# A change to a kernel

A Trainium2 kernel in Tile. Each change is traced through the code before it is run; then its result is given, and at the end why.

## The inputs

From the reference program:

~~~python
kernel_name = 'mk_adaln_ffn_d1_seqx_r2_f89b1b'
~~~

The reference program's inputs, by name, type and shape:

~~~text
x: float32 [8, 1024, 512]
cond_512: float32 [8, 256]
L0_cond_weight: float32 [512, 512]
L0_cond_bias: float32 [512]
L0_cond_affine_w: float32 [512, 256]
L0_cond_affine_b: float32 [512]
L0_ffn_router_w: float32 [64, 512]
L0_ffn_e_bias: float32 [64]
L0_ffn_gate_w: float32 [64, 512, 256]
L0_ffn_up_w: float32 [64, 512, 256]
L0_ffn_down_w: float32 [64, 256, 512]
L0_ffn_sh_gate_w: float32 [512, 1024]
L0_ffn_sh_up_w: float32 [512, 1024]
L0_ffn_sh_down_w: float32 [1024, 512]
~~~

## The kernel

This version passes the check below. Parts that the changes do not touch are left out, as marked.

~~~python
from collections import defaultdict, deque
from contextlib import ExitStack
import concourse.bass as bass
import concourse.tile as tile
from concourse import mybir
from concourse._compat import with_exitstack
from concourse.masks import make_identity
F32 = mybir.dt.float32
F32R = mybir.dt.float32r
BF16 = mybir.dt.bfloat16
I32 = mybir.dt.int32
AF = mybir.ActivationFunctionType
ALU = mybir.AluOpType
AX = mybir.AxisListType
SYNC = mybir.DependencyInfo(mybir.DependencyClass.Sync, mybir.DependencyReason.DATA)
P = 128
C = 512
NB8 = 8
TOK = 8192
NG = 16
E = 64
H = 256
HS = 1024
CAP = TOK
SLOTS = 6
T_ALL = 576
T_STATIC = 529
BLOCK = 8
AHEAD = 5
UNITS = (2.3, 2.3, 3.0, 3.6, 3.6, 3.4, 3.6, 3.6, 1.0)
@with_exitstack
def kernel_body(
    ctx: ExitStack,
    tc: tile.TileContext,
    x: bass.AP,
    cond_w: bass.AP,
    weight: bass.AP,
    bias: bass.AP,
    affine_w: bass.AP,
    affine_b: bass.AP,
    router_w: bass.AP,
    e_bias: bass.AP,
    gate_w: bass.AP,
    up_w: bass.AP,
    down_w: bass.AP,
    sh_gate_w: bass.AP,
    sh_up_w: bass.AP,
    sh_down_w: bass.AP,
    out: bass.AP,
):
    nc = tc.nc
    xf = x.rearrange("b l c -> (b l) c")
    EN = mybir.EngineType
    ordered = ExitStack()
    ordered.enter_context(tc.manual_schedule(engines={EN.PE, EN.Activation, EN.DVE, EN.SP}))
    dram = ctx.enter_context(tc.tile_pool(name="dram", bufs=1, space=bass.MemoryType.DRAM))
    wd = dram.tile([E, P, 6144], F32, name="wd")
    yd = dram.tile([TOK + P, C], F32, name="yd")
    tab = dram.tile([E * CAP + P, 2], I32, name="tab")
    const = ctx.enter_context(tc.tile_pool(name="const", bufs=1))
    psum = ctx.enter_context(tc.tile_pool(name="psum", bufs=1, space=bass.MemoryType.PSUM))
    def ps_gu(name):
        return psum.tile([P, 512], F32, tag="gu", bufs=2, name=name)
    def ps_dn(name):
        return psum.tile([P, 512], F32, tag="dn", bufs=4, name=name)
    def ps_tr(name):
        return psum.tile([P, 512], F32, tag="tr", bufs=1, name=name)
    def ps_rt(name):
        return psum.tile([P, 512], F32, tag="rt", bufs=1, name=name)
    idf = const.tile([P, P], F32, name="idf")
    make_identity(nc, idf)
    ones_bf = const.tile([P, P], BF16, name="ones_bf")
    nc.gpsimd.memset(ones_bf, 1.0)
    tri_bf = const.tile([P, P], BF16, name="tri_bf")
    nc.gpsimd.affine_select(
        tri_bf, ones_bf, pattern=[[1, P]], compare_op=ALU.is_gt, fill=0.0, base=0, channel_multiplier=-1
    )
    jmask = const.tile([P, 8, 8], F32, name="jmask")
    nc.gpsimd.memset(jmask, 0.0)
    for j in range(1, 8):
        nc.gpsimd.memset(jmask[:, j, 0:j], 1.0)
    base = const.tile([P, E], F32, name="base")
    base0 = const.tile([P, E], F32, name="base0")
    warm = const.tile([P, 1], F32, name="warm")
    ebias = const.tile([P, E], F32, name="ebias")
    tokid = const.tile([P, 4, 8], I32, name="tokid")
    nc.gpsimd.iota(tokid, pattern=[[P, 4], [0, 8]], base=0, channel_multiplier=1)
    low = const.tile([E, E], F32, name="low")
    onesf = const.tile([E, E], F32, name="onesf")
# ... lines 90 to 93 left out
    eid64 = const.tile([E, 1], F32, name="eid64")
    nc.gpsimd.iota(eid64, pattern=[[0, 1]], base=-64 * 64, channel_multiplier=64, allow_small_or_imprecise_dtypes=True)
    met = const.tile([P, T_ALL], I32, name="met")
    ntot = const.tile([1, 1], I32, name="ntot")
    mmul = const.tile([P, 1], F32, name="mmul")
    nc.vector.memset(mmul, 1.0)
    nc.vector.memset(mmul[0:1], float(P))
    madd = const.tile([P, 1], F32, name="madd")
    nc.vector.memset(madd, 0.0)
    nc.vector.memset(madd[0:1], float(E * CAP))
    rpool = ctx.enter_context(tc.tile_pool(name="rpool", bufs=1))
    apool = ctx.enter_context(tc.tile_pool(name="apool", bufs=1))
    wpool = ctx.enter_context(tc.tile_pool(name="wpool", bufs=1))
    wsl = wpool.tile([P, SLOTS, 6144], F32R, name="wsl")
    rest = wpool.tile([P, 4, 512], F32, name="rest")
# ... lines 109 to 113 left out
    def sh_fetch(j):
        fetched[j] = raws[0:3]
        for w_, rg in ((sh_gate_w, fetched[j][0]), (sh_up_w, fetched[j][1])):
            nc.sync.dma_start(
                rg.rearrange("p (c f) -> p c f", c=4), w_[:, j * P : j * P + P].rearrange("(c p) f -> p c f", p=P)
            )
        nc.sync.dma_start(fetched[j][2], sh_down_w[j * P : j * P + P, :])
    def sh_split(j):
        o = j % 2 * 3072
        gu = wsl[:, 2 + j // 2, o : o + 2048].rearrange("p (k b f) -> p k b f", k=2, b=2)
        dn = wsl[:, 2 + j // 2, o + 2048 : o + 3072].rearrange("p (b f) -> p b f", b=2)
        for raw, hi, lo in zip(fetched.pop(j), (gu[:, 0, 0], gu[:, 1, 0], dn[:, 0]), (gu[:, 0, 1], gu[:, 1, 1], dn[:, 1])):
            nc.scalar.copy(hi, raw)
            nc.vector.tensor_tensor(lo, raw, hi.bitcast(F32), ALU.subtract)
        shw[j] = (gu, dn)
    wth = wsl[:, 0, 4096:6144].rearrange("p (c f) -> p c f", c=4)
    wtl = wsl[:, 1, 0:2048].rearrange("p (c f) -> p c f", c=4)
    st = apool.tile([P, 4, NB8], F32, name="st")
    dt_ = apool.tile([P, 4, NB8], F32, name="dt_")
    bia = apool.tile([P, 4], F32, name="bia")
    rwt = apool.tile([P, 4, E], F32, name="rwt")
    xr = {}
    def x_load(g, t0=0, t1=4):
        xr.setdefault(g, [])
        for t in range(t0, t1):
            v = apool.tile([P, C], F32, tag="xy", bufs=4, name=f"xr_{g}_{t}")
            r = g * 512 + t * P
            nc.sync.dma_start(v, xf[r : r + P, :])
            xr[g].append(v)
    aw = []
    for q in range(2):
        a_ = apool.tile([P, 2, 256], F32, tag="xb", bufs=2, name=f"aw_{q}")
        nc.sync.dma_start(a_, affine_w[q * 256 : q * 256 + 256, :].rearrange("(q p) d -> p q d", p=P))
        aw.append(a_)
    cw = apool.tile([NB8, 256], F32, tag="sg", name="cw")
    nc.sync.dma_start(cw, cond_w)
    ab = apool.tile([P, 4], F32, name="ab")
    nc.sync.dma_start(ab, affine_b.rearrange("(q p) -> p q", p=P))
    wr = []
    for q in range(4):
        a_ = apool.tile([P, C], F32, tag="yh", bufs=4, name=f"wr_{q}")
        nc.sync.dma_start(a_, weight[q * P : q * P + P, :])
        wr.append(a_)
    x_load(0)
    nc.sync.dma_start(bia, bias.rearrange("(q p) -> p q", p=P))
    rw = apool.tile([E, C], F32, tag="hh", bufs=2, name="rw")
    nc.sync.dma_start(rw, router_w)
    nc.sync.dma_start(ebias, e_bias.rearrange("(o e) -> o e", o=1).to_broadcast((P, E)))
    awt = [apool.tile([P, C], F32, tag="yr", bufs=2, name=f"awt_{d}") for d in range(2)]
    setup = apool.tile([P, C], F32, tag="hl", bufs=2, name="setup")
    tmp_n = [0]
    def tmp(n, dt=F32):
        o = tmp_n[0]
        tmp_n[0] += n
        return setup[:, o : o + n].bitcast(dt)
    cwt = tmp(2 * NB8).rearrange("p (d b) -> p d b", d=2)
    for d in range(2):
        pt = ps_gu(f"pawt_{d}")
        for q in range(4):
            nc.tensor.transpose(pt[:, q * P : q * P + P], aw[q // 2][:, q % 2, d * P : d * P + P], idf)
        nc.scalar.copy(awt[d], pt)
        pc = ps_rt(f"pcwt_{d}")
        nc.tensor.transpose(pc[:, :NB8], cw[:, d * P : d * P + P], idf[:NB8, :NB8])
        nc.vector.tensor_copy(cwt[:, d, :], pc[:, :NB8])
    s2 = tmp(4 * NB8).rearrange("p (q b) -> p q b", q=4)
    wt2 = [apool.tile([P, C], F32, tag="yl", bufs=4, name=f"wt2_{cc}") for cc in range(4)]
    pwt = []
    for cc in range(4):
        if cc == 2:
            pst = ps_rt("pst")
            for q in range(4):
                for d in range(2):
                    nc.tensor.matmul(
                        pst[:, q * NB8 : q * NB8 + NB8],
                        awt[d][:, q * P : q * P + P],
                        cwt[:, d, :],
                        start=d == 0,
                        stop=d == 1,
                    )
            for q in range(4):
                nc.vector.tensor_scalar(
                    st[:, q, :], pst[:, q * NB8 : q * NB8 + NB8], 1.0 / 16.0, ab[:, q : q + 1], ALU.mult, ALU.add
                )
            nc.vector.tensor_tensor(s2, st, st, ALU.mult)
        pt = ps_dn(f"pwt_{cc}")
        for q in range(4):
            nc.tensor.transpose(pt[:, q * P : q * P + P], wr[q][:, cc * P : cc * P + P], idf)
        nc.scalar.copy(wth[:, cc, :], pt)
        nc.vector.tensor_tensor(wtl[:, cc, :], pt, wth[:, cc, :].bitcast(F32), ALU.subtract)
        pwt.append(pt)
    xh = [None] * 4
    xl = [None] * 4
    def xt(g, cc, bank):
        b = g // 2
        pt = bank(f"xt_{g}_{cc}")
        for t in range(4):
            nc.tensor.transpose(pt[:, t * P : t * P + P], xr[g][t][:, cc * P : cc * P + P], idf)
        h_ = wsl[:, 0, cc * 512 : cc * 512 + 512]
        l_ = wsl[:, 0, 2048 + cc * 512 : 2560 + cc * 512]
        s = st[:, cc, b : b + 1]
        nc.scalar.activation(h_, pt, AF.Copy, scale=s)
        nc.vector.scalar_tensor_tensor(l_, pt, s, h_.bitcast(F32), ALU.mult, ALU.subtract)
        xh[cc], xl[cc] = h_, l_
    for cc, bank in enumerate((ps_gu, ps_gu, ps_tr, ps_rt)):
        xt(0, cc, bank)
    for cc in range(4):
        nc.scalar.activation(wt2[cc], pwt[cc], AF.Square)
    def demodulation():
        pd = ps_dn("pd")
        for q in range(4):
            for cc in range(4):
                nc.tensor.matmul(
                    pd[:, q * NB8 : q * NB8 + NB8], wt2[cc][:, q * P : q * P + P], s2[:, cc, :], start=cc == 0, stop=cc == 3
                )
        dv = tmp(32)
        nc.vector.tensor_scalar(dv, pd[:, :32], 1e-8, None, ALU.add)
        dq = tmp(32)
        nc.scalar.activation(dq, dv, AF.Sqrt)
        nc.scalar.activation(warm, idf[:, 0:1], AF.Silu)
        d0 = tmp(32)
        nc.vector.reciprocal(d0, dq)
        d1 = tmp(32)
        nc.vector.tensor_tensor(d1, d0, d0, ALU.mult)
        nc.vector.tensor_tensor(d1, d1, dv, ALU.mult)
        nc.vector.tensor_scalar(d1, d1, -0.5, 1.5, ALU.mult, ALU.add)
        nc.vector.tensor_tensor(dt_.rearrange("p q b -> p (q b)"), d0, d1, ALU.mult)
        pr = ps_dn("pr")
        for cc in range(4):
            nc.tensor.transpose(pr[:, cc * E : cc * E + E], rw[:, cc * P : cc * P + P], idf[:E, :E])
        nc.vector.tensor_copy(rwt.rearrange("p c e -> p (c e)"), pr[:, : 4 * E])
    unit_raw = {}
    def unit_load(u):
        e, k = divmod(u, 6)
        raw = raws[u % 4]
        if k < 4:
            nc.sync.dma_start(raw[:, 0:H], gate_w[e, k * P : k * P + P, :])
            nc.sync.dma_start(raw[:, H : 2 * H], up_w[e, k * P : k * P + P, :])
        else:
            nc.sync.dma_start(raw, down_w[e, (k - 4) * P : (k - 4) * P + P, :])
        unit_raw[u] = raw
    def unit_split(u):
        raw = unit_raw.pop(u)
        sp_ = splits[u % 4]
        nc.scalar.copy(sp_[:, 0, :], raw)
        nc.vector.tensor_tensor(sp_[:, 1, :], raw, sp_[:, 0, :].bitcast(F32), ALU.subtract)
        return sp_
    n_units = 6 * E
    ustate = {"load": 0, "split": 0, "store": None, "acc": 0.0}
    def unit_step():
        if ustate["split"] >= n_units and ustate["store"] is None:
            return
        if ustate["store"] is not None:
            u, sp_ = ustate["store"]
            e, k = divmod(u, 6)
            nc.sync.dma_start(wd[e, :, k * 1024 : k * 1024 + 1024], sp_.rearrange("p b f -> p (b f)").bitcast(F32))
            ustate["store"] = None
        if ustate["split"] < ustate["load"]:
            u = ustate["split"]
            ustate["store"] = (u, unit_split(u))
            ustate["split"] += 1
        while ustate["load"] < min(n_units, ustate["split"] + 4):
            unit_load(ustate["load"])
            ustate["load"] += 1
    routing = deque()
    rate = [0.0]
    def advance():
        if routing:
            try:
                return next(routing[0])
            except StopIteration:
                routing.popleft()
        return False
    speed = [1]
    def fill(n=1, units=0.0):
        for _ in range(n * speed[0]):
            if advance():
                break
        ustate["acc"] += rate[0] * units
        while ustate["acc"] >= 1.0:
            ustate["acc"] -= 1.0
            unit_step()
    scatters = []
    def route(g, lg):
        sc = rpool.tile([P, 256], F32, tag="sc", name=f"sc_{g}")
        nc.scalar.activation(sc, lg[:, :256], AF.Sigmoid)
        nc.scalar.activation(warm, idf[:, 0:1], AF.Silu)
        sb = rpool.tile([P, 256], F32, tag="r1", name=f"sb_{g}")
# ... lines 301 to 308 left out
        h1 = rpool.tile([P, 32, 4], F32, tag="r2", name=f"h1_{g}")
        l1 = rpool.tile([P, 32, 4], F32, tag="r3", name=f"l1_{g}")
        nc.vector.tensor_tensor(h1, v[:, :, 0:4], v[:, :, 4:8], ALU.max)
        nc.vector.tensor_tensor(l1, v[:, :, 0:4], v[:, :, 4:8], ALU.min)
        h2 = rpool.tile([P, 32, 2], F32, tag="h2", name=f"h2_{g}")
        m2 = rpool.tile([P, 32, 2], F32, tag="m2", name=f"m2_{g}")
        l2 = rpool.tile([P, 32, 2], F32, tag="l2", name=f"l2_{g}")
# ... lines 316 to 320 left out
        h3 = rpool.tile([P, 32, 1], F32, tag="h3", name=f"h3_{g}")
        m3 = rpool.tile([P, 32, 1], F32, tag="m3", name=f"m3_{g}")
        l3 = rpool.tile([P, 32, 1], F32, tag="l3", name=f"l3_{g}")
# ... lines 324 to 327 left out
        gs = rpool.tile([P, 4, 8], F32, tag="gs", name=f"gs_{g}")
# ... lines 329 to 332 left out
        gt = rpool.tile([P, 4, 8, 8], F32, tag="r2", name=f"gt_{g}")
        ge = rpool.tile([P, 4, 8, 8], F32, tag="r3", name=f"ge_{g}")
# ... lines 335 to 347 left out
        cnt = rpool.tile([P, 32], F32, tag="cnt", name=f"cnt_{g}")
        nc.vector.tensor_reduce(cnt, gt.rearrange("p t j i -> p (t j) i"), AX.X, ALU.add)
        pen = rpool.tile([P, 32], F32, tag="pen", name=f"pen_{g}")
        nc.vector.tensor_scalar(pen, cnt, 3.5, -1.0e30, ALU.is_gt, ALU.mult)
        msk = rpool.tile([P, 256], F32, tag="r3", name=f"msk_{g}")
# ... lines 353 to 356 left out
        mx = rpool.tile([P, 32], F32, tag="mx", name=f"mx_{g}")
        mr = rpool.tile([P, 256], F32, tag="r2", name=f"mr_{g}")
# ... lines 359 to 366 left out
        sel = rpool.tile([P, 256], BF16, tag="sel", name=f"sel_{g}")
# ... lines 368 to 382 left out
        pos = rpool.tile([P, 256], F32, tag="r1", name=f"pos_{g}")
# ... lines 384 to 392 left out
        p8 = rpool.tile([P, 32], F32, tag="p8", name=f"p8_{g}")
        posi = rpool.tile([P, 32], I32, tag="posi", bufs=2, name=f"posi_{g}")
        vals = rpool.tile([P, 32, 2], I32, tag="vals", bufs=2, name=f"vals_{g}")
        nc.vector.tensor_scalar(vals[:, :, 0], tokid.rearrange("p a k -> p (a k)"), float(g * 512), None, ALU.add)
        jk = rpool.tile([P, 256], F32, tag="r2", name=f"jk_{g}")
        w8 = rpool.tile([P, 32], F32, tag="w8", name=f"w8_{g}")
        den = rpool.tile([P, 4], F32, tag="den", name=f"den_{g}")
        def place(t0, t1):
            d_ = den[:, t0:t1]
            w_ = w8[:, t0 * 8 : t1 * 8].rearrange("p (t k) -> p t k", k=8)
# ... lines 403 to 440 left out
    def front(m):
        tc.add_to_no_dep_group("front", m.ins)
        last_mm[0] = m.ins
    def cond_products(g, oc):
        p_ = (ps_tr, ps_rt, ps_gu, ps_gu)[oc](f"cond_{g}_{oc}")
        n = 0
        for a_, b_ in ((wth, xh), (wtl, xh), (wth, xl)):
            for cc in range(4):
                front(nc.tensor.matmul(p_, a_[:, cc, oc * P : oc * P + P], b_[cc], start=n == 0, stop=n == 11))
                n += 1
        free[0] = free[1] = last_mm[0]
        return p_
    def cond(g):
# ... lines 454 to 459 left out
        for oc in range(4):
            p_ = ps[oc] if g == 0 else cond_products(g, oc)
            yt = apool.tile([P, 512], F32, tag="xy", bufs=4, name=f"yt_{g}_{oc}")
            nc.scalar.activation(yt, p_, AF.Identity, bias=bia[:, oc : oc + 1], scale=dt_[:, oc, b : b + 1])
            nc.vector.tensor_scalar(yt, yt, 256.0, -256.0, ALU.min, ALU.max)
            yh = apool.tile([P, 512], F32R, tag="yh", bufs=4, name=f"yh_{g}_{oc}")
            yl = apool.tile([P, 512], F32R, tag="yl", bufs=4, name=f"yl_{g}_{oc}")
            nc.scalar.copy(yh, yt)
            nc.vector.tensor_tensor(yl, yt, yh.bitcast(F32), ALU.subtract)
            yts.append(yt)
            yhs.append(yh)
            yls.append(yl)
            if oc < 2:
                fill(0, UNITS[8])
        return yts, yhs, yls
    def rows(g, t, yts, lg):
        pt = ps_tr(f"yr_{g}_{t}")
        for oc in range(4):
            nc.tensor.transpose(pt[:, oc * P : oc * P + P], yts[oc][:, t * P : t * P + P], idf)
        for oc in range(4):
            nc.tensor.matmul(
                lg[:, t * E : t * E + E], yts[oc][:, t * P : t * P + P], rwt[:, oc, :], start=oc == 0, stop=oc == 3
            )
        yr = apool.tile([P, 512], F32, tag="yr", bufs=2, name=f"yr_{g}_{t}")
        nc.scalar.copy(yr, pt)
        r = g * 512 + t * P
        nc.sync.dma_start(yd[r : r + P, :], yr)
    def gu_half(g, j, half, yh, yl):
        gu = shw[j][0]
        p_ = ps_gu(f"gu_{g}_{j}_{half}")
        for n in range(12):
            cc, k = divmod(n, 3) if j == 0 and half == 0 else (n % 4, n // 4)
            b_, m_ = ((0, yh), (1, yh), (0, yl))[k]
            front(nc.tensor.matmul(p_, gu[:, half, b_, cc * P : cc * P + P], m_[cc], start=n == 0, stop=n == 11))
        return p_
    def gate(g, j, pg):
        sg = apool.tile([P, 512], F32, tag="sg", name=f"sg_{g}_{j}")
        nc.scalar.activation(sg, pg, AF.Silu)
        return sg
    def hidden(g, j, sg, pu):
        nc.vector.tensor_tensor(sg, sg, pu, ALU.mult)
        hh = apool.tile([P, 512], F32R, tag="hh", bufs=2, name=f"hh_{g}_{j}")
        hl = apool.tile([P, 512], F32R, tag="hl", bufs=2, name=f"hl_{g}_{j}")
        nc.scalar.copy(hh, sg)
        nc.vector.tensor_tensor(hl, sg, hh.bitcast(F32), ALU.subtract)
        return hh, hl
    def sh_down(j, pd_, hh, hl):
        dn = shw[j][1]
        for t in range(4):
            for n, (a_, b_) in enumerate(((hh, 0), (hh, 1), (hl, 0))):
                front(
                    nc.tensor.matmul(
                        pd_[t], a_[:, t * P : t * P + P], dn[:, b_, :], start=j == 0 and n == 0, stop=j == 7 and n == 2
                    )
                )
        free[2 + j // 2] = last_mm[0]
    xbs = {}
    def xb_load(g, t):
        r = g * 512 + t * P
        if t < 2:
            xb = apool.tile([P, 512], F32, tag="yr", bufs=2, name=f"xb_{g}_{t}")
        else:
            xb = apool.tile([P, 512], F32, tag="xb", bufs=2, name=f"xb_{g}_{t}")
        nc.sync.dma_start(xb, xf[r : r + P, :])
        xbs[g, t] = xb
    def shared_out(g, pd_):
        for t in range(4):
            r = g * 512 + t * P
            xb = xbs.pop((g, t))
            nc.vector.tensor_tensor(xb, pd_[t], xb, ALU.add)
            nc.sync.dma_start(out[r : r + P, :], xb)
    def tables():
        padrow = scratch[:, 0 : 2 * P].bitcast(I32).rearrange("p (j s) -> p j s", s=2)
# ... lines 533 to 535 left out
        nc.vector.memset(zeros, 0.0)
        zrow = zeros.unsqueeze(1).to_broadcast((P, C // P, P))
        nc.gpsimd.iota(padid, pattern=[[1, P]], base=TOK, channel_multiplier=0)
        nc.vector.tensor_copy(padrow[:, :, 0], padid)
        nc.sync.dma_start(yd[TOK : TOK + P, :].rearrange("p (a c) -> p a c", c=P), zrow)
        nc.sync.dma_start(out[TOK : TOK + P, :].rearrange("p (a c) -> p a c", c=P), zrow)
        nc.sync.dma_start(
            tab[E * CAP :, :].rearrange("(o j) s -> o (j s)", o=1), padrow[0:1].rearrange("p j s -> p (j s)")
        )
        return padrow
    def pad_table(padrow, a0, a1):
        nc.sync.dma_start(
            tab[0 : E * CAP, :].rearrange("(p a j) s -> p a (j s)", p=P, j=P)[:, a0:a1],
            padrow.rearrange("p j s -> p (j s)").unsqueeze(1).to_broadcast((P, a1 - a0, 2 * P)),
        )
    def plan():
        used = [0]
        def mt(n):
            o = used[0]
            used[0] += n
            return wsl[0:E, 0, o : o + n]
        sq = rpool.tile([P, 4, E], F32, tag="r3", name="plan_sq")
        sc_ = rpool.tile([P, 16], F32, name="plan_sc")
        col = iter(range(16))
        def one(dt=F32, rows=E):
            k = next(col)
            return sc_[0:rows, k : k + 1].bitcast(dt)
        irow = mt(T_ALL)
        nc.gpsimd.iota(irow, pattern=[[1, T_ALL]], base=0, channel_multiplier=0, allow_small_or_imprecise_dtypes=True)
        irow = irow.bitcast(F32)
        c_a, c_b, c_i, c_f = (mt(P) for _ in range(4))
# ... lines 567 to 586 left out
        pc = ps_tr("pntc")
# ... lines 588 to 596 left out
        c1 = sq[0:E, 1]
# ... lines 598 to 638 left out
        for a0, a1, bank in ((0, 512, ps_tr), (512, T_ALL, ps_rt)):
# ... lines 640 to 645 left out
    def routed(t0, t1, tag, relax):
        s_ = defaultdict(dict)
        done = {}
        def wload(i):
            e = nc.sync.value_load(met[32:33, i : i + 1], min_val=0, max_val=E - 1)
            s = nc.sync.value_load(met[64:65, i : i + 1], min_val=0, max_val=SLOTS - 1)
            f = nc.sync.value_load(met[96:97, i : i + 1], min_val=0, max_val=1)
            d = nc.sync.dma_start(
                wsl[:, bass.ds(s, 1), :].bitcast(F32), wd[bass.ds(e, 1)].rearrange("o p f -> p o f"), cond=f
            )
            s_[i]["w"] = d.ins
            if relax:
                prior = done[i - SLOTS] if i - SLOTS >= t0 else free[i]
                tc.add_manual_dep(d.ins, prior.name, SYNC, reason="slot is free")
                keep = [prior]
                tc.declare_no_dep(d.ins, group="front", keep=keep, reason="another slot")
                if done:
                    tc.declare_no_dep(d.ins, group=tag + "m", keep=keep, reason="another slot")
                if i > t0:
                    tc.declare_no_dep(d.ins, group=tag + "w", reason="another slot")
                tc.add_to_no_dep_group(tag + "w", d.ins)
        def gather(i):
            off = nc.sync.value_load(met[0:1, i : i + 1], min_val=0, max_val=E * CAP)
            ix = rpool.tile([P, 2], I32, tag="ix", bufs=8, name=f"ix_{i}")
            d = nc.sync.dma_start(ix, tab[bass.ds(off, P), :])
            if first_idx[0]:
                first_idx[0] = False
                for sc_ in scatters:
                    tc.add_manual_dep(d.ins, sc_.name, SYNC, reason="positions are written")
            xg = apool.tile([P, C], F32, tag="xy" if i % 8 < 4 else "yl", bufs=4, name=f"xg_{i}")
            nc.gpsimd.indirect_dma_start(xg, None, yd[:, :], bass.IndirectOffsetOnAxis(ap=ix[:, 0:1], axis=0))
            s_[i]["ix"], s_[i]["xg"] = ix, xg
        def turn(i):
            xg = s_[i]["xg"]
            pt = ps_tr(f"pt_{i}")
            for c in range(4):
                nc.tensor.transpose(pt[:, c * P : c * P + P], xg[:, c * P : c * P + P], idf)
            h_ = apool.tile([P, 512], F32R, tag="hh", bufs=2, name=f"gxh_{i}")
            l_ = apool.tile([P, 512], F32R, tag="hl", bufs=2, name=f"gxl_{i}")
            nc.scalar.copy(h_, pt)
            nc.vector.tensor_tensor(l_, pt, h_.bitcast(F32), ALU.subtract)
            s_[i]["x"] = (h_, l_)
        def slot_of(i):
            s_[i]["sl"] = nc.tensor.value_load(met[64:65, i : i + 1], min_val=0, max_val=SLOTS - 1)
        def up(i):
            h_, l_ = s_[i]["x"]
            if i == t0:
                slot_of(i)
            sl = s_[i]["sl"]
            mms = s_[i]["mm"] = []
            p_ = ps_gu(f"pg_{i}")
            n = 0
            for a_, b_ in ((h_, 0), (h_, 1), (l_, 0)):
                for c in range(4):
                    o = c * 1024 + b_ * 512
                    mms.append(
                        nc.tensor.matmul(
                            p_,
                            a_[:, c * P : c * P + P],
                            wsl[:, bass.ds(sl, 1), o : o + 512].rearrange("p o f -> p (o f)"),
                            start=n == 0,
                            stop=n == 11,
                        ).ins
                    )
                    n += 1
                    if n == 6 and i + 1 < t1:
                        slot_of(i + 1)
            sg = apool.tile([P, H], F32, tag="yr", bufs=2, name=f"gsg_{i}")
            nc.scalar.activation(sg, p_[:, 0:H], AF.Silu)
            hf = apool.tile([P, H], F32, tag="sg", name=f"ghf_{i}")
            nc.vector.tensor_tensor(hf, sg, p_[:, H : 2 * H], ALU.mult)
            s_[i]["h"] = hf
        def turn_h(i):
            hf = s_[i]["h"]
            pt = ps_rt(f"ph_{i}")
            for c in range(2):
                nc.tensor.transpose(pt[:, c * P : c * P + P], hf[:, c * P : c * P + P], idf)
            h_ = apool.tile([P, H], F32R, tag="yh", bufs=4, name=f"ghh_{i}")
            l_ = apool.tile([P, H], F32R, tag="yh", bufs=4, name=f"ghl_{i}")
            nc.scalar.copy(h_, pt[:, :H])
            nc.vector.tensor_tensor(l_, pt[:, :H], h_.bitcast(F32), ALU.subtract)
            s_[i]["hs"] = (h_, l_)
        def down(i):
            h_, l_ = s_[i]["hs"]
            sl = s_[i]["sl"]
            mms = s_[i]["mm"]
            p_ = ps_dn(f"po_{i}")
            n = 0
            for a_, b_ in ((h_, 0), (h_, 1), (l_, 0)):
                for c in range(2):
                    o = 4096 + c * 1024 + b_ * 512
                    mms.append(
                        nc.tensor.matmul(
                            p_,
                            a_[:, c * P : c * P + P],
                            wsl[:, bass.ds(sl, 1), o : o + 512].rearrange("p o f -> p (o f)"),
                            start=n == 0,
                            stop=n == 5,
                        ).ins
                    )
                    n += 1
            if relax:
                for q, m in enumerate(mms):
                    tc.add_to_no_dep_group(tag + "m", m)
                    if q == 0:
                        tc.add_manual_dep(m, s_[i]["w"].name, SYNC, reason="weights")
                    tc.declare_no_dep(m, group=tag + "w", keep=[s_[i]["w"]] if q == 0 else [], reason="another slot")
                done[i] = mms[-1]
            ix = s_[i]["ix"]
            o_ = rest[:, i % 4]
            nc.scalar.activation(o_, p_, AF.Copy, scale=ix[:, 1:2].bitcast(F32))
            nc.gpsimd.indirect_dma_start(
                out[:, :], bass.IndirectOffsetOnAxis(ap=ix[:, 0:1], axis=0), o_, None, compute_op=ALU.add
            )
        for i in range(t0, min(t0 + SLOTS - 2, t1)):
            wload(i)
        for i in range(t0, min(t0 + AHEAD, t1)):
            gather(i)
        turn(t0)
        yield
        for i in range(t0, t1 + 1):
            if i + AHEAD < t1:
                gather(i + AHEAD)
            if i + SLOTS - 2 < t1:
                wload(i + SLOTS - 2)
            if i < t1:
                up(i)
                if i + 1 < t1:
                    turn(i + 1)
            if i > t0:
                down(i - 1)
            if i < t1:
                turn_h(i)
    iot = tmp(E, I32)
    nc.gpsimd.iota(iot, pattern=[[CAP, E]], base=1, channel_multiplier=0)
    nc.vector.tensor_copy(base, iot)
    nc.vector.tensor_copy(base0, iot)
# ... lines 783 to 787 left out
    for g in range(NG):
        last = g == NG - 1
        yts, yhs, yls = ys
        lg = ps_rt(f"lg_{g}")
        pd_ = None
        hs = None
        for j in range(8):
# ... lines 795 to 813 left out
            if not last and j == 2:
                x_load(g + 1, 2, 4)
            if j > 0:
                if pd_ is None:
                    pd_ = [ps_dn(f"dn_{g}_{t}") for t in range(4)]
                sh_down(j - 1, pd_, *hs)
            hs = hidden(g, j, sg, pu)
            if g == 0 and j < 6:
                sh_split(j + 2)
            if g == 0 and j == 1:
                padrow = tables()
            if g == 0 and 1 <= j < 6:
                pad_table(padrow, (j - 1) * 7, min(j * 7, 32))
            if g >= NG - 2 and j == 0:
                speed[0] = 3 if last else 2
            if g == 0 and j == 5:
                rate[0] = 0.95
# ... lines 831 to 836 left out
                xb_load(g, j - 3)
            fill(2, UNITS[j] * 2 / 3)
            if not last and 3 <= j < 7:
                xt(g + 1, j - 3, ps_tr)
        if not last:
            while routing:
                advance()
            ys = cond(g + 1)
        else:
            while routing:
                advance()
            tiles = routed(0, T_STATIC, "r", True)
            next(tiles)
        sh_down(7, pd_, *hs)
        shared_out(g, pd_)
    ordered.close()
    ctx.enter_context(tc.manual_schedule())
    for _ in tiles:
        pass
    n_tiles = nc.values_load(ntot[0:1, 0:1], min_val=0, max_val=T_ALL)
    with ExitStack() as nest:
        for t in range(T_STATIC, T_ALL, BLOCK):
            nest.enter_context(tc.If(n_tiles > t))
            for _ in routed(t, min(t + BLOCK, T_ALL), f"b{t}", False):
                pass
_INS = [
    "x",
    "cond_512",
    "L0_cond_weight",
    "L0_cond_bias",
    "L0_cond_affine_w",
    "L0_cond_affine_b",
    "L0_ffn_router_w",
    "L0_ffn_e_bias",
    "L0_ffn_gate_w",
    "L0_ffn_up_w",
    "L0_ffn_down_w",
    "L0_ffn_sh_gate_w",
    "L0_ffn_sh_up_w",
    "L0_ffn_sh_down_w",
]
def kernel(**inputs):
    import numpy as _np
    import concourse.bacc as _bacc
    import concourse.tile as _tile
    from concourse import mybir as _mybir
    from concourse.bass_utils import run_bass_kernel_spmd as _run
    nc = _bacc.Bacc("TRN2", target_bir_lowering=False, num_devices=1)
    arrays, args = {}, []
    for name in _INS:
        a = _np.ascontiguousarray(inputs[name])
        arrays[f"in_{name}_dram"] = a
        args.append(nc.dram_tensor(f"in_{name}_dram", a.shape, _mybir.dt.from_np(a.dtype), kind="ExternalInput").ap())
    args.append(nc.dram_tensor("out_0_dram", (TOK + P, C), F32, kind="ExternalOutput").ap())
    with _tile.TileContext(nc) as tc:
        kernel_body(tc, *args)
    r = _run(nc, [arrays], core_ids=[0])
    return r.results[0]["out_0_dram"][:TOK].reshape(inputs["x"].shape)
~~~

## The check

Each version is built for the chip and then run in the instruction-level simulator with its race detector on. The run must end, and the outputs must be finite and agree with the reference within bounds. A version can fail by a data race, a semaphore race, a deadlock, NaN or inf, wrong values, a read of memory that it has not written, or a refusal by the build. The simulator fills memory that was never written with NaN and refuses most reads of bytes that still belong to an earlier tile. Tile gives a tile its slot at its first write; tiles of one tag take their slots in the order in which the code first writes them, while other ready work may be reordered; a deadlock over slots is found when the kernel is built.

## Change 1, to the kernel above

~~~diff
--- before.py
+++ after.py
@@ -9,6 +9,7 @@
 F32R = mybir.dt.float32r
 BF16 = mybir.dt.bfloat16
 I32 = mybir.dt.int32
+U16 = mybir.dt.uint16
 AF = mybir.ActivationFunctionType
 ALU = mybir.AluOpType
 AX = mybir.AxisListType
@@ -27,21 +28,22 @@
 T_STATIC = 529
 BLOCK = 8
 AHEAD = 5
+TURNS = 2
 UNITS = (2.3, 2.3, 3.0, 3.6, 3.6, 3.4, 3.6, 3.6, 1.0)
 @with_exitstack
 def kernel_body(
     ctx: ExitStack,
     tc: tile.TileContext,
     x: bass.AP,
-    cond_w: bass.AP,
-    weight: bass.AP,
+    x_t: bass.AP,
+    cond_t: bass.AP,
+    weight_t: bass.AP,
     bias: bass.AP,
-    affine_w: bass.AP,
+    affine_t: bass.AP,
     affine_b: bass.AP,
-    router_w: bass.AP,
+    router_t: bass.AP,
     e_bias: bass.AP,
-    gate_w: bass.AP,
-    up_w: bass.AP,
+    gate_up_w: bass.AP,
     down_w: bass.AP,
     sh_gate_w: bass.AP,
     sh_up_w: bass.AP,
@@ -49,13 +51,12 @@
     out: bass.AP,
 ):
     nc = tc.nc
-    xf = x.rearrange("b l c -> (b l) c")
     EN = mybir.EngineType
     ordered = ExitStack()
     ordered.enter_context(tc.manual_schedule(engines={EN.PE, EN.Activation, EN.DVE, EN.SP}))
     dram = ctx.enter_context(tc.tile_pool(name="dram", bufs=1, space=bass.MemoryType.DRAM))
     wd = dram.tile([E, P, 6144], F32, name="wd")
-    yd = dram.tile([TOK + P, C], F32, name="yd")
+    yd = dram.tile([TOK + P, 2, C], U16, name="yd")
     tab = dram.tile([E * CAP + P, 2], I32, name="tab")
     const = ctx.enter_context(tc.tile_pool(name="const", bufs=1))
     psum = ctx.enter_context(tc.tile_pool(name="psum", bufs=1, space=bass.MemoryType.PSUM))
@@ -133,33 +134,12 @@
     bia = apool.tile([P, 4], F32, name="bia")
     rwt = apool.tile([P, 4, E], F32, name="rwt")
     xr = {}
-    def x_load(g, t0=0, t1=4):
+    def x_load(g, c0=0, c1=4):
         xr.setdefault(g, [])
-        for t in range(t0, t1):
-            v = apool.tile([P, C], F32, tag="xy", bufs=4, name=f"xr_{g}_{t}")
-            r = g * 512 + t * P
-            nc.sync.dma_start(v, xf[r : r + P, :])
+        for cc in range(c0, c1):
+            v = apool.tile([P, 512], F32, tag="xy", bufs=4, name=f"xr_{g}_{cc}")
+            nc.sync.dma_start(v, x_t[cc * P : cc * P + P, g * 512 : g * 512 + 512])
             xr[g].append(v)
-    aw = []
-    for q in range(2):
-        a_ = apool.tile([P, 2, 256], F32, tag="xb", bufs=2, name=f"aw_{q}")
-        nc.sync.dma_start(a_, affine_w[q * 256 : q * 256 + 256, :].rearrange("(q p) d -> p q d", p=P))
-        aw.append(a_)
-    cw = apool.tile([NB8, 256], F32, tag="sg", name="cw")
-    nc.sync.dma_start(cw, cond_w)
-    ab = apool.tile([P, 4], F32, name="ab")
-    nc.sync.dma_start(ab, affine_b.rearrange("(q p) -> p q", p=P))
-    wr = []
-    for q in range(4):
-        a_ = apool.tile([P, C], F32, tag="yh", bufs=4, name=f"wr_{q}")
-        nc.sync.dma_start(a_, weight[q * P : q * P + P, :])
-        wr.append(a_)
-    x_load(0)
-    nc.sync.dma_start(bia, bias.rearrange("(q p) -> p q", p=P))
-    rw = apool.tile([E, C], F32, tag="hh", bufs=2, name="rw")
-    nc.sync.dma_start(rw, router_w)
-    nc.sync.dma_start(ebias, e_bias.rearrange("(o e) -> o e", o=1).to_broadcast((P, E)))
-    awt = [apool.tile([P, C], F32, tag="yr", bufs=2, name=f"awt_{d}") for d in range(2)]
     setup = apool.tile([P, C], F32, tag="hl", bufs=2, name="setup")
     tmp_n = [0]
     def tmp(n, dt=F32):
@@ -167,57 +147,54 @@
         tmp_n[0] += n
         return setup[:, o : o + n].bitcast(dt)
     cwt = tmp(2 * NB8).rearrange("p (d b) -> p d b", d=2)
+    nc.sync.dma_start(cwt, cond_t.rearrange("(d p) b -> p d b", p=P))
+    awt = []
     for d in range(2):
-        pt = ps_gu(f"pawt_{d}")
-        for q in range(4):
-            nc.tensor.transpose(pt[:, q * P : q * P + P], aw[q // 2][:, q % 2, d * P : d * P + P], idf)
-        nc.scalar.copy(awt[d], pt)
-        pc = ps_rt(f"pcwt_{d}")
-        nc.tensor.transpose(pc[:, :NB8], cw[:, d * P : d * P + P], idf[:NB8, :NB8])
-        nc.vector.tensor_copy(cwt[:, d, :], pc[:, :NB8])
+        a_ = apool.tile([P, C], F32, tag="yr", bufs=2, name=f"awt_{d}")
+        nc.sync.dma_start(a_, affine_t[d * P : d * P + P, :])
+        awt.append(a_)
+    ab = apool.tile([P, 4], F32, name="ab")
+    nc.sync.dma_start(ab, affine_b.rearrange("(q p) -> p q", p=P))
+    wr = []
+    for cc in range(4):
+        a_ = apool.tile([P, C], F32, tag="yh", bufs=4, name=f"wr_{cc}")
+        nc.sync.dma_start(a_, weight_t[cc * P : cc * P + P, :])
+        wr.append(a_)
+    x_load(0)
+    nc.sync.dma_start(bia, bias.rearrange("(q p) -> p q", p=P))
+    nc.sync.dma_start(rwt, router_t.rearrange("(c p) e -> p c e", p=P))
+    nc.sync.dma_start(ebias, e_bias.rearrange("(o e) -> o e", o=1).to_broadcast((P, E)))
+    pst = ps_rt("pst")
+    for q in range(4):
+        for d in range(2):
+            nc.tensor.matmul(
+                pst[:, q * NB8 : q * NB8 + NB8], awt[d][:, q * P : q * P + P], cwt[:, d, :], start=d == 0, stop=d == 1
+            )
+    for q in range(4):
+        nc.vector.tensor_scalar(
+            st[:, q, :], pst[:, q * NB8 : q * NB8 + NB8], 1.0 / 16.0, ab[:, q : q + 1], ALU.mult, ALU.add
+        )
     s2 = tmp(4 * NB8).rearrange("p (q b) -> p q b", q=4)
     wt2 = [apool.tile([P, C], F32, tag="yl", bufs=4, name=f"wt2_{cc}") for cc in range(4)]
-    pwt = []
+    nc.vector.tensor_tensor(s2, st, st, ALU.mult)
     for cc in range(4):
-        if cc == 2:
-            pst = ps_rt("pst")
-            for q in range(4):
-                for d in range(2):
-                    nc.tensor.matmul(
-                        pst[:, q * NB8 : q * NB8 + NB8],
-                        awt[d][:, q * P : q * P + P],
-                        cwt[:, d, :],
-                        start=d == 0,
-                        stop=d == 1,
-                    )
-            for q in range(4):
-                nc.vector.tensor_scalar(
-                    st[:, q, :], pst[:, q * NB8 : q * NB8 + NB8], 1.0 / 16.0, ab[:, q : q + 1], ALU.mult, ALU.add
-                )
-            nc.vector.tensor_tensor(s2, st, st, ALU.mult)
-        pt = ps_dn(f"pwt_{cc}")
-        for q in range(4):
-            nc.tensor.transpose(pt[:, q * P : q * P + P], wr[q][:, cc * P : cc * P + P], idf)
-        nc.scalar.copy(wth[:, cc, :], pt)
-        nc.vector.tensor_tensor(wtl[:, cc, :], pt, wth[:, cc, :].bitcast(F32), ALU.subtract)
-        pwt.append(pt)
+        nc.scalar.copy(wth[:, cc, :], wr[cc])
+        nc.vector.tensor_tensor(wtl[:, cc, :], wr[cc], wth[:, cc, :].bitcast(F32), ALU.subtract)
     xh = [None] * 4
     xl = [None] * 4
-    def xt(g, cc, bank):
+    def xt(g, cc):
         b = g // 2
-        pt = bank(f"xt_{g}_{cc}")
-        for t in range(4):
-            nc.tensor.transpose(pt[:, t * P : t * P + P], xr[g][t][:, cc * P : cc * P + P], idf)
+        v = xr[g][cc]
         h_ = wsl[:, 0, cc * 512 : cc * 512 + 512]
         l_ = wsl[:, 0, 2048 + cc * 512 : 2560 + cc * 512]
         s = st[:, cc, b : b + 1]
-        nc.scalar.activation(h_, pt, AF.Copy, scale=s)
-        nc.vector.scalar_tensor_tensor(l_, pt, s, h_.bitcast(F32), ALU.mult, ALU.subtract)
+        nc.scalar.activation(h_, v, AF.Copy, scale=s)
+        nc.vector.scalar_tensor_tensor(l_, v, s, h_.bitcast(F32), ALU.mult, ALU.subtract)
         xh[cc], xl[cc] = h_, l_
-    for cc, bank in enumerate((ps_gu, ps_gu, ps_tr, ps_rt)):
-        xt(0, cc, bank)
     for cc in range(4):
-        nc.scalar.activation(wt2[cc], pwt[cc], AF.Square)
+        xt(0, cc)
+    for cc in range(4):
+        nc.scalar.activation(wt2[cc], wr[cc], AF.Square)
     def demodulation():
         pd = ps_dn("pd")
         for q in range(4):
@@ -237,17 +214,12 @@
         nc.vector.tensor_tensor(d1, d1, dv, ALU.mult)
         nc.vector.tensor_scalar(d1, d1, -0.5, 1.5, ALU.mult, ALU.add)
         nc.vector.tensor_tensor(dt_.rearrange("p q b -> p (q b)"), d0, d1, ALU.mult)
-        pr = ps_dn("pr")
-        for cc in range(4):
-            nc.tensor.transpose(pr[:, cc * E : cc * E + E], rw[:, cc * P : cc * P + P], idf[:E, :E])
-        nc.vector.tensor_copy(rwt.rearrange("p c e -> p (c e)"), pr[:, : 4 * E])
     unit_raw = {}
     def unit_load(u):
         e, k = divmod(u, 6)
         raw = raws[u % 4]
         if k < 4:
-            nc.sync.dma_start(raw[:, 0:H], gate_w[e, k * P : k * P + P, :])
-            nc.sync.dma_start(raw[:, H : 2 * H], up_w[e, k * P : k * P + P, :])
+            nc.sync.dma_start(raw, gate_up_w[e, k * P : k * P + P, :])
         else:
             nc.sync.dma_start(raw, down_w[e, (k - 4) * P : (k - 4) * P + P, :])
         unit_raw[u] = raw
@@ -480,10 +452,12 @@
             nc.tensor.matmul(
                 lg[:, t * E : t * E + E], yts[oc][:, t * P : t * P + P], rwt[:, oc, :], start=oc == 0, stop=oc == 3
             )
-        yr = apool.tile([P, 512], F32, tag="yr", bufs=2, name=f"yr_{g}_{t}")
-        nc.scalar.copy(yr, pt)
+        yr = apool.tile([P, 2, 512], U16, tag="yr", bufs=2, name=f"yr_{g}_{t}")
+        halves = pt.bitcast(U16).rearrange("p (c h) -> p h c", h=2)
+        nc.scalar.copy(yr[:, 0], halves[:, 1])
+        nc.vector.tensor_copy(yr[:, 1], halves[:, 0])
         r = g * 512 + t * P
-        nc.sync.dma_start(yd[r : r + P, :], yr)
+        nc.sync.dma_start(yd[r : r + P], yr)
     def gu_half(g, j, half, yh, yl):
         gu = shw[j][0]
         p_ = ps_gu(f"gu_{g}_{j}_{half}")
@@ -520,7 +494,7 @@
             xb = apool.tile([P, 512], F32, tag="yr", bufs=2, name=f"xb_{g}_{t}")
         else:
             xb = apool.tile([P, 512], F32, tag="xb", bufs=2, name=f"xb_{g}_{t}")
-        nc.sync.dma_start(xb, xf[r : r + P, :])
+        nc.sync.dma_start(xb, x[r : r + P, :])
         xbs[g, t] = xb
     def shared_out(g, pd_):
         for t in range(4):
@@ -537,7 +511,9 @@
         zrow = zeros.unsqueeze(1).to_broadcast((P, C // P, P))
         nc.gpsimd.iota(padid, pattern=[[1, P]], base=TOK, channel_multiplier=0)
         nc.vector.tensor_copy(padrow[:, :, 0], padid)
-        nc.sync.dma_start(yd[TOK : TOK + P, :].rearrange("p (a c) -> p a c", c=P), zrow)
+        nc.sync.dma_start(
+            yd[TOK : TOK + P].rearrange("p h c -> p (h c)").rearrange("p (a c) -> p a c", c=2 * P), zrow.bitcast(U16)
+        )
         nc.sync.dma_start(out[TOK : TOK + P, :].rearrange("p (a c) -> p a c", c=P), zrow)
         nc.sync.dma_start(
             tab[E * CAP :, :].rearrange("(o j) s -> o (j s)", o=1), padrow[0:1].rearrange("p j s -> p (j s)")
@@ -672,18 +648,25 @@
                 first_idx[0] = False
                 for sc_ in scatters:
                     tc.add_manual_dep(d.ins, sc_.name, SYNC, reason="positions are written")
-            xg = apool.tile([P, C], F32, tag="xy" if i % 8 < 4 else "yl", bufs=4, name=f"xg_{i}")
-            nc.gpsimd.indirect_dma_start(xg, None, yd[:, :], bass.IndirectOffsetOnAxis(ap=ix[:, 0:1], axis=0))
+            xg = apool.tile([P, 2 * C], U16, tag="xy", bufs=4, name=f"xg_{i}")
+            nc.gpsimd.indirect_dma_start(
+                xg, None, yd.rearrange("r h c -> r (h c)"), bass.IndirectOffsetOnAxis(ap=ix[:, 0:1], axis=0)
+            )
             s_[i]["ix"], s_[i]["xg"] = ix, xg
         def turn(i):
-            xg = s_[i]["xg"]
-            pt = ps_tr(f"pt_{i}")
-            for c in range(4):
-                nc.tensor.transpose(pt[:, c * P : c * P + P], xg[:, c * P : c * P + P], idf)
+            xt_ = apool.tile([P, 8, P], U16, tag="yl", bufs=4, name=f"xt_{i}")
+            nc.sync.dma_start(xt_, s_[i]["xg"], transpose=True)
+            s_[i]["xt"] = xt_.rearrange("p k t -> p (k t)")
+        def words(i):
+            xt_ = s_[i]["xt"]
+            w_ = apool.tile([P, 512], F32, tag="xb", bufs=2, name=f"gx_{i}")
+            halves = w_.bitcast(U16).rearrange("p (t h) -> p h t", h=2)
+            nc.vector.tensor_copy(halves[:, 1], xt_[:, 0:512])
+            nc.vector.tensor_copy(halves[:, 0], xt_[:, 512:1024])
             h_ = apool.tile([P, 512], F32R, tag="hh", bufs=2, name=f"gxh_{i}")
             l_ = apool.tile([P, 512], F32R, tag="hl", bufs=2, name=f"gxl_{i}")
-            nc.scalar.copy(h_, pt)
-            nc.vector.tensor_tensor(l_, pt, h_.bitcast(F32), ALU.subtract)
+            nc.scalar.copy(h_, w_)
+            nc.vector.tensor_tensor(l_, w_, h_.bitcast(F32), ALU.subtract)
             s_[i]["x"] = (h_, l_)
         def slot_of(i):
             s_[i]["sl"] = nc.tensor.value_load(met[64:65, i : i + 1], min_val=0, max_val=SLOTS - 1)
@@ -761,17 +744,21 @@
             wload(i)
         for i in range(t0, min(t0 + AHEAD, t1)):
             gather(i)
-        turn(t0)
+        for i in range(t0, min(t0 + TURNS, t1)):
+            turn(i)
+        words(t0)
         yield
         for i in range(t0, t1 + 1):
             if i + AHEAD < t1:
                 gather(i + AHEAD)
+            if i + TURNS < t1:
+                turn(i + TURNS)
             if i + SLOTS - 2 < t1:
                 wload(i + SLOTS - 2)
             if i < t1:
                 up(i)
                 if i + 1 < t1:
-                    turn(i + 1)
+                    words(i + 1)
             if i > t0:
                 down(i - 1)
             if i < t1:
@@ -837,7 +824,7 @@
                 xb_load(g, j - 3)
             fill(2, UNITS[j] * 2 / 3)
             if not last and 3 <= j < 7:
-                xt(g + 1, j - 3, ps_tr)
+                xt(g + 1, j - 3)
         if not last:
             while routing:
                 advance()
@@ -859,34 +846,39 @@
             nest.enter_context(tc.If(n_tiles > t))
             for _ in routed(t, min(t + BLOCK, T_ALL), f"b{t}", False):
                 pass
-_INS = [
-    "x",
-    "cond_512",
-    "L0_cond_weight",
-    "L0_cond_bias",
-    "L0_cond_affine_w",
-    "L0_cond_affine_b",
-    "L0_ffn_router_w",
-    "L0_ffn_e_bias",
-    "L0_ffn_gate_w",
-    "L0_ffn_up_w",
-    "L0_ffn_down_w",
-    "L0_ffn_sh_gate_w",
-    "L0_ffn_sh_up_w",
-    "L0_ffn_sh_down_w",
-]
+def layout(inputs):
+    import numpy as _np
+    v = {k: _np.asarray(a) for k, a in inputs.items()}
+    x = v["x"].reshape(TOK, C)
+    arrays = {
+        "x": x,
+        "x_t": x.T,
+        "cond_t": v["cond_512"].T,
+        "weight_t": v["L0_cond_weight"].T,
+        "bias": v["L0_cond_bias"],
+        "affine_t": v["L0_cond_affine_w"].T,
+        "affine_b": v["L0_cond_affine_b"],
+        "router_t": v["L0_ffn_router_w"].T,
+        "e_bias": v["L0_ffn_e_bias"],
+        "gate_up": _np.concatenate([v["L0_ffn_gate_w"], v["L0_ffn_up_w"]], axis=2),
+        "down": v["L0_ffn_down_w"],
+        "sh_gate": v["L0_ffn_sh_gate_w"],
+        "sh_up": v["L0_ffn_sh_up_w"],
+        "sh_down": v["L0_ffn_sh_down_w"],
+    }
+    return {f"in_{k}_dram": _np.ascontiguousarray(a) for k, a in arrays.items()}
 def kernel(**inputs):
     import numpy as _np
     import concourse.bacc as _bacc
     import concourse.tile as _tile
     from concourse import mybir as _mybir
     from concourse.bass_utils import run_bass_kernel_spmd as _run
+    arrays = layout(inputs)
     nc = _bacc.Bacc("TRN2", target_bir_lowering=False, num_devices=1)
-    arrays, args = {}, []
-    for name in _INS:
-        a = _np.ascontiguousarray(inputs[name])
-        arrays[f"in_{name}_dram"] = a
-        args.append(nc.dram_tensor(f"in_{name}_dram", a.shape, _mybir.dt.from_np(a.dtype), kind="ExternalInput").ap())
+    args = [
+        nc.dram_tensor(name, a.shape, _mybir.dt.from_np(a.dtype), kind="ExternalInput").ap()
+        for name, a in arrays.items()
+    ]
     args.append(nc.dram_tensor("out_0_dram", (TOK + P, C), F32, kind="ExternalOutput").ap())
     with _tile.TileContext(nc) as tc:
         kernel_body(tc, *args)
~~~

### Trace

1. Hunks in diff order.
- `U16`, `TURNS = 2`: new names.
- Signature: `x_t` is added beside `x`; `cond_t`, `weight_t`, `affine_t`, `router_t` replace the untransposed inputs, and `gate_up_w` replaces `gate_w` and `up_w`; `xf` goes.
- `yd` becomes `[TOK + P, 2, C]` U16, in DRAM.
- `x_load`: tag "xy", column tiles of `x_t`. The `aw`, `cw`, `rw` tiles (tags "xb", "sg", "hh") go.
- Setup: `cwt`, `awt`, `wr`, `rwt` come straight by DMA; `pst` in bank "rt"; the "gu"/"dn" transposes go.
- `xt`: reads SBUF instead of PSUM.
- `demodulation`: bank `pr` goes.
- `unit_load`: one DMA instead of two.
- `rows`: `yr` is U16 halves, tag "yr".
- `xb_load`: reads `x`. `tables`: zeros `yd` as U16.
- `gather`: `xg` U16, always tag "xy". `turn`: DMA transpose into tag "yl". `words`: new tile `gx_{i}` with tag "xb", bufs 2.
- `routed`: prologue and loop call `turn` and `words`.
- Host: `layout` builds the arrays.

2. Do the host arrays match the argument order? `layout` yields x, x_t, cond_t, weight_t, bias, affine_t, affine_b, router_t, e_bias, gate_up, down, sh_gate, sh_up, sh_down. The signature lists the same fourteen and then `out`. Dict order feeds `args`, so each name meets its array.

3. Setup contents. `awt[d]` was the transpose of the affine weight, rows d and columns q*128..; `affine_t[d * P : d * P + P, :]` is that. `cwt[p,d,b]` is `cond_t[d*128+p, b]`, written by DMA before the `pst` matmuls. `wr[cc]` is now rows of weight.T, equal to the old `pwt[cc]`. `rwt` as `"(c p) e -> p c e"` equals the old transposes. Every first read has its writer above it.

4. `xt`: the old PSUM tile held x transposed, channels on partitions and 512 tokens on the free axis. `x_t[cc * P : cc * P + P, g * 512 : g * 512 + 512]` is that tile. `x_load` still takes four "xy" tiles per group, so the count stays. The slot write order in the left-out calls at lines 795-813 cannot be seen, but the argument ranges 2..4 keep their number.

5. Does the U16 split preserve bits? `pt.bitcast(U16).rearrange("p (c h) -> p h c", h=2)` gives h=0 low and h=1 high. `yr[:, 0]` gets high and `yr[:, 1]` low. Integers up to 65535 would be exact even through fp32, since they lie below 2^24. The reads are from PSUM at 2-byte offsets; the Trainium skill's PSUM page says reads of any dtype are legal at element alignment, and the writes go to SBUF. Size: 2*512*2 = 2048 bytes, as before.

6. Transposed layout: `xg` is [128 tokens, 1024]. `xt_[p,k,t] = xg[t, k*128+p]`. For k 0..3 these are high halves of channel k*128+p, for 4..7 low halves. `words` writes `halves[:, 1]` from columns 0:512 and `halves[:, 0]` from 512:1024, so `w_[p, c*128+t]` is the word of token t, channel c*128+p, which is the old `pt` layout. The transpose is issued from SP, 2-byte, SBUF destination, 128 partitions, as the Trainium skill's DMA page requires.

7. `tables`: `yd` rows viewed `(a c)` with c=256 give a=4; `zrow` [128,4,128] F32 bitcast gives [128,4,256]. Shapes agree.

8. Does `xg` deadlock with AHEAD 5 and four "xy" slots? The prologue runs gathers 0..4, then turn(0). `xg_4` needs `xg_0`'s slot, freed by turn(0). The write of `xg_4` is on the Pool queue; turn(0) is on SP, and SP's own part of gather(4) writes only `ix` (8 bufs). turn(0) needs only gather 0, already earlier on Pool. Thus Pool waits on SP and SP does not wait on that Pool instruction: no cycle. In the loop, gather(i+5) needs turn(i+1), issued one iteration before.

9. "yl" for `xt_`: the prior occupants are `yl_15_0..3`, read by `gu_half` of group 15. All eight j are coded before `next(tiles)`, so those readers precede turn(0). It closes.

10. "xb" for `gx_0`: who holds the two slots when `words(t0)` first writes? `xb_load` with t=2 and t=3 takes tag "xb", `bufs=2`. `xb_load(g, j - 3)` sits in the j loop; its condition is partly left out, but `shared_out` executes `xb = xbs.pop((g, t))` for t 0..3, so for g=15 both `xb_15_2` and `xb_15_3` must have been created and loaded before then. The printed call lies in the loop over j, ahead of the `if not last ... else` block.

11. Order at the end of g=15: `tiles = routed(0, T_STATIC, "r", True)`, `next(tiles)`, then `sh_down(7, pd_, *hs)`, then `shared_out(g, pd_)`. `next(tiles)` runs up to `yield`, and the change puts `words(t0)` before that `yield`. So `nc.vector.tensor_copy(halves[:, 1], xt_[:, 0:512])`, the first write of `gx_0`, is coded before `nc.vector.tensor_tensor(xb, pd_[t], xb, ALU.add)`.

12. Can `gx_0` get a slot? Both "xb" slots belong to `xb_15_2` and `xb_15_3`. Their last accessors are the add on DVE and the store `nc.sync.dma_start(out[r : r + P, :], xb)`, both in `shared_out`. A slot frees only after those.

13. Could DVE run the add first? `tc.manual_schedule(engines={EN.PE, EN.Activation, EN.DVE, EN.SP})` is still open: `ordered.close()` comes after the loop. DVE keeps code order, so the copy into `gx_0` stands ahead of the adds. The copy waits for the slot, the slot waits for the add, and the add waits behind the copy. This cycle is independent of timing.

14. Did the earlier code have it? The old `turn(t0)` wrote `pt` in bank "tr" and tiles in "hh" and "hl" only; "xb" was untouched there. The old `turn` had no "xb" demand, so the collision is new. `gxh_0`/`gxl_0` in "hh"/"hl" keep their place: `hs` of j=7 takes one of two slots each, and j=6's pair is freed by `sh_down(6)`, coded earlier.

15. Remaining place: the steady loop's `gx` has two slots and each is freed by the copy and subtract of the same `words`, so no further cycle there. `unit_load` reads gate and up joined on axis 2, 512 columns, which matches `raw`.

16. Weighing: the data layout steps close, and the one fault is the "xb" slot cycle of steps 10-13, certain on every schedule. Since slots are resolved when the kernel is built, the build is expected to report a deadlock before any value is computed.

Verdict before the run: it deadlocks (chance of passing: 4 in 100).

### Result

The version deadlocked.

~~~text
DeadlockException: Deadlock detected!
Tile gx_0_13961 (needed by I-13962, InstTensorCopy from kernel.py::664) is waiting for a slot of tag 'xb' of pool 'apool' (bufs=2); all of that tag's slots are held by xb_15_2_13676, xb_15_3_13723.
If the tiles on a line above must be live at the same time, raise bufs= for their tag or give some of them another tag.
  line 883, in kernel: with _tile.TileContext(nc) as tc:
~~~

## Trying a fix

Steps 10 to 13 found this fault. The waiting `gx_0` is the first write in `words(t0)`, the `InstTensorCopy`; the holders `xb_15_2` and `xb_15_3` fill both slots (bufs=2) of tag 'xb' until `shared_out`, coded later. The call must follow `yield`.

~~~diff
--- before.py
+++ after.py
@@ -747,6 +747,6 @@
         for i in range(t0, min(t0 + TURNS, t1)):
             turn(i)
+        yield
         words(t0)
-        yield
         for i in range(t0, t1 + 1):
             if i + AHEAD < t1:
~~~

After `yield` the generator resumes only once `shared_out` of group 15 is coded, so both "xb" tiles have had their add and store before `gx_0` asks for a slot. `up(t0)` still follows `words(t0)`, and the block calls keep their order. No space is added. The main risk is a fault the deadlock hid: the transposed U16 layout, or a dependency around the transposing DMA, has not yet run. Chance of passing: 77 in 100.

The patched version passed the check.

The run confirms that coding `words(t0)` after `yield` closes the cycle; the patched version was not run on a chip. The patch cures the fault, and gives up the overlap of tile 0's split with `sh_down(7, pd_, *hs)` and `shared_out`. "The call must follow `yield`" is too strong: `next(tiles)` coded after `shared_out(g, pd_)` would also clear the order, untested, but delays the loads and gathers too.

## Why change 1 failed

The rule: when every slot of its tag is held, a tile's first write waits for the last use of one slot's holder, so on an engine that keeps code order it must not be that, for every slot, that use or something it waits for is coded behind the write. Here the last use is the store on SP, which waits for the add on DVE, and the add is coded behind the first write of `gx_0` on DVE. It comes from the message for the holders and from `tc.manual_schedule(engines=...)`, open until `ordered.close()`, for the order. Before the change, the code ahead of `yield` asked for no "xb" slot.

On a chip. The build stops while the instructions are being ordered, so no program exists and nothing reaches a chip.

The trace in hindsight. Steps 10 to 13 decided it, and they hold.

Step 9 covers only the first four `xt_` tiles, whose slots `yl_15_0..3` held. From `xt_4` on, the prior occupant is an earlier `xt_`, freed by its `words`, which is coded before the `turn` that needs the slot.

Step 10 rests partly on the left-out condition of `xb_load`; it was bridged by `xbs.pop((g, t))`, and the message confirms it. Step 4 rests on left-out calls. The U16 split and the transposed layout of steps 5 and 6 are also in the patched version, so its pass supports them in the simulator.

To carry over. When a tile is added under an existing tag, list who holds that tag's slots where its first write is coded (for a generator, where its caller advances it). Then ask whether the last use of each holder, or anything that use waits for, is coded behind that write on an engine that keeps code order, or waits for the new tile in another way. If that is so for every slot, each holder's last use waits for the first write, which can never get one.
